# A change to a kernel

A Trainium2 kernel in raw Bass. Each change is traced through the code before it is run; then its result is given, and at the end why.

## The inputs

From the reference program:

~~~python
kernel_name = 'mk_decoder_preln_d1_seqx_r2_9893c3'
~~~

The reference program's inputs, by name, type and shape:

~~~text
x: float32 [8, 512, 512]
ctx_1024: float32 [8, 512, 512]
L0_attn_queries: float32 [4, 128, 512]
L0_attn_combiners: float32 [4, 512, 128]
L0_xattn_Wq: float32 [512, 512]
L0_xattn_bq: float32 [512]
L0_xattn_Wk: float32 [512, 512]
L0_xattn_bk: float32 [512]
L0_xattn_Wv: float32 [512, 512]
L0_xattn_bv: float32 [512]
L0_ffn_router_w: float32 [512, 16]
L0_ffn_router_b: float32 [16]
L0_ffn_w_gate: float32 [16, 512, 704]
L0_ffn_w_up: float32 [16, 512, 704]
L0_ffn_w_down: float32 [16, 704, 512]
L0_ffn_sw_gate: float32 [512, 704]
L0_ffn_sw_up: float32 [512, 704]
L0_ffn_sw_down: float32 [704, 512]
~~~

## The kernel

This version passes the check below. Parts that the changes do not touch are left out, as marked.

~~~python
from contextlib import ExitStack
import concourse.bass as bass
from concourse import mybir
F32 = mybir.dt.float32
F32R = mybir.dt.float32r
BF16 = mybir.dt.bfloat16
I32 = mybir.dt.int32
U32 = mybir.dt.uint32
U16 = mybir.dt.uint16
ALU = mybir.AluOpType
ACT = mybir.ActivationFunctionType
AX_X = mybir.AxisListType.X
P = 128
B, S, D = 8, 512, 512
NT = S // P
NC = D // P
H = NC
N = B * S
E, K, F = 16, 2, 704
CAP = -(-5 * N * K // (4 * E))
ET = CAP // P
NSLOT = E * ET
FC = -(-F // P)
FH = F - (FC - 1) * P
GU = 2 * (FC - 1) + 1
WC = GU + FC
PAD = CAP
EPS = 1e-5
SCALE = float(D) ** -0.5
BANKS = 8
ROWS = 98
XS = 3
WARM = 28
def three_pass(pe, out, parts, ready=None):
    last = None
    for c, (lh, ll, rh, rl) in enumerate(parts):
        if ready is not None:
            ready(c)
        for i, (left, right) in enumerate([(lh, rh), (lh, rl), (ll, rh)]):
            last = pe.matmul(out, left, right, start=(c == 0 and i == 0), stop=(c == len(parts) - 1 and i == 2))
    return last
def build(nc, a):
    Y = nc.dram_tensor("tokens_normed", (N + PAD, 2 * D), U16, kind="Internal").ap()
    slots = nc.dram_tensor("slots", (E * CAP, 2), F32, kind="Internal").ap()
    means = nc.dram_tensor("means", (B, S), F32, kind="Internal").ap()
    combiners = nc.dram_tensor("combiners_top", (P, H * H * P), F32, kind="Internal").ap()
    key_column = nc.dram_tensor("key_row", (D,), F32, kind="Internal").ap()
    with ExitStack() as ctx:
        def sb(name, shape, dt):
            return ctx.enter_context(nc.sbuf_tensor(name, shape, dt))
        base, _ = nc.bump_sbuf(ROWS * D * 4)
        placed = []
        def at(row, shape, dt=F32):
            placed.append(row)
            return nc.alloc_sbuf_tensor_at(f"buffer{len(placed)}", [P] + shape, dt, offset=base + int(row * D * 4))
        shared = {
            "ident": sb("ident", [P, P], F32),
            "slot_list": sb("slot_list", [P, NSLOT, 2], F32),
            "slots": slots,
            "means": means,
            "combiners": combiners,
            "key_column": key_column,
            "ps": [ctx.enter_context(nc.psum_tensor(f"ps{i}", [P, 512], F32)) for i in range(BANKS)],
        }
        attn = phase1(nc, ctx, a, Y, shared, at)
        phase2(nc, ctx, a, Y, shared, at, attn)
def phase1(nc, ctx, a, Y, shared, at):
    out = a["out"]
    ident, slot_list, slots = shared["ident"], shared["slot_list"], shared["slots"]
    means, key_column = shared["means"], shared["key_column"]
    combiners = shared["combiners"].rearrange("p (h n) -> p h n", h=H)
    ps = shared["ps"]
    def sb(name, shape, dt):
        return ctx.enter_context(nc.sbuf_tensor(name, shape, dt))
    def sem(name):
        return ctx.enter_context(nc.semaphore(name))
    BANK = {"Y1T": (0, 1, 2, 3), "V": (5, 6, 7, 4), "Q": (5, 6, 7, 4), "G": (1,),
            "T": (6, 7, 0, 1), "SC": (2, 3, 4, 5), "M": (7,), "PT": (0, 1, 2, 3), "A": (5, 6, 7, 0), "PV": (1, 2, 3, 4),
            "W": (2, 3, 4, 5), "LP": (6,), "LX": (7,), "X": (7,)}
    LATE = {"V2": 2, "V3": 3}
    BY_DMA = range(1, B - 1)
    COLUMN = {"INIT": 0, "INIT1": 1, "INIT2": 2, "INIT3": 3}
    def value_tiles(name, b):
        if name == "V":
            return range(NT) if b < B - 1 else [0, 1]
        return [LATE[name]] if name in LATE else []
    OTHER_BANK = {("V", B - 1): (4, 5, 6, 7), ("Q", B - 1): (6, 7, 0, 1), ("A", 0): (6, 7, 0, 1)}
    def bank_of(step, b, i=0):
        return ps[OTHER_BANK.get((step, b), BANK[step])[i]]
    s_mm = {k: ctx.enter_context(nc.semaphore(f"s_mm_{k}")) for k in BANK}
    s_ev = {k: ctx.enter_context(nc.semaphore(f"s_ev_{k}")) for k in BANK}
    def filled(eng, step, b, i=0):
        eng.wait_ge(s_mm[step], len(BANK[step]) * b + i + 1)
    def y1_filled(eng, b, c):
        eng.wait_ge(s_mm["Y1T"], NC * (b > 0) + c + 1)
    def drained(eng, step, b, i=0):
        if 0 <= b < B:
            eng.wait_ge(s_ev[step], len(BANK[step]) * b + i + 1)
    WH, WL = at(22, [NC, D], F32R), at(26, [NC, D], F32R)
    VWH, VWL = at(30, [NC, D], F32R), at(34, [NC, D], F32R)
    QT = at(0, [H, H, P])
    CT = at(4, [H, H * P])
# ... lines 103 to 110 left out
    before = sb("before", [P, P], BF16)
# ... lines 112 to 115 left out
    magic, flip = sb("magic", [P, NT], I32), sb("flip", [P, NT], I32)
# ... lines 117 to 122 left out
    G = at(12, [H * P])
    g_hi, g_lo = at(12, [H * P], F32R), at(43, [H * P], F32R)
    M = at(13, [H * P])
# ... lines 126 to 138 left out
    def halves(b, t):
        return halves_last[t] if b == B - 1 else halves_rows[t % 2]
    TOKEN_PLACE = (0, 1, 0, 2, 1, 2, 1, 2)
    def token_rows(places, shape, dt=F32):
        parts = [at(row, shape, dt) for row in places]
        return lambda b: parts[TOKEN_PLACE[b]]
    th, tl, tw = (token_rows((44, 57, 52), [NC, S], F32R), token_rows((40, 62, 84), [NC, S], F32R),
                  token_rows((40, 62, 84), [NC, S]))
    turned_places = [[at(row, [2 * NC, P], U16) for row in rows]
                     for rows in ((48, 49, 96, 97), (56, 61, 66, 52), (56, 61, 66, 94))]
    def turned(b, t):
        return turned_places[min(b, 2)][t]
    def token_halves(b, t):
        return tw(b)[:, :, t * P:(t + 1) * P].bitcast(U16).rearrange("p c (n two) -> p c n two", two=2)
# ... lines 153 to 155 left out
    def word_halves(t):
        return y1_words[:, :, t * P:(t + 1) * P].bitcast(U16).rearrange("p c (n two) -> p c n two", two=2)
    ph, pl = y1h, y1l
    P_BY_DMA = 2
    p_planes = [at(44 + t, [2, D], U16) for t in range(P_BY_DMA)]
    p_turned = [at(row, [2 * NC, P], U16) for row in (12, 43)]
    BY_PE = range(P_BY_DMA, NT)
    PE_COLS = slice(P_BY_DMA * P, S)
# ... lines 164 to 201 left out
    s_turn, s_ttop, s_tlow, s_th, s_tl = (sem(f"s_{k}") for k in ("turn", "ttop", "tlow", "th", "tl"))
# ... lines 203 to 215 left out
    def centre(eng, b):
        eng.wait_ge(s_xT, 16 * (b + 1))
        eng.wait_ge(s_mrow, 16 * (b + 1))
        by_tile = mean_row[:].rearrange("q (p t) -> q t p", t=NT)
        for c in range(NC):
            tokens = xT[:, c, :].rearrange("q (t p) -> q t p", t=NT)
            eng.tensor_tensor(tokens, tokens, by_tile, ALU.subtract).then_inc(s_centred, 1)
    def sync(sp):
        def load_x(b):
            if b >= XS:
                sp.wait_ge(s_out, 16 * (b - XS + 1))
            sp.dma_start(x[b % XS][:], a["x"][b].rearrange("(t p) d -> p t d", p=P)).then_inc(s_x[b % XS], 16)
        def load_transposed(b):
            sp.dma_start(xT[:], a["xT"][b].rearrange("(c p) n -> p c n", p=P)).then_inc(s_xT, 16)
        def load_context(b):
            sp.dma_start(craw[:], a["ctxT"][b].rearrange("(c p) k -> p c k", p=P)).then_inc(s_c, 16)
        for j in range(NC):
            rows = slice(j * P, (j + 1) * P)
            sp.dma_start(wq_raw[:, j, :], a["WqT"][rows, :]).then_inc(s_wqk[j], 16)
            sp.dma_start(wk_raw[:, j, :], a["WkT"][rows, :]).then_inc(s_wqk[j], 16)
            for t in range(2 * j, min(2 * j + 2, NT)):
                sp.dma_start(x[0][:, t, :], a["x"][0, t * P:(t + 1) * P, :]).then_inc(s_x0[t], 16)
        sp.dma_start(wv_raw[:], a["Wv"].rearrange("(c p) n -> p c n", p=P)).then_inc(s_wv, 16)
        def first_loads():
            load_context(0)
            sp.dma_start(wq_rows[:], a["Wq"].rearrange("(p c) d -> p c d", c=NC)).then_inc(s_wq_rows, 16)
            sp.dma_start(bk_row[:], a["bk"].partition_broadcast(P)).then_inc(s_wq_rows, 16)
            sp.dma_start(wk_rows[:], a["Wk"].rearrange("(c p) d -> p c d", p=P)).then_inc(s_wk_rows, 16)
            sp.dma_start(bq_row[:], a["bq"].partition_broadcast(P)).then_inc(s_wk_rows, 16)
            load_x(1)
            for dst, src in ((bv_all[:], a["bv"].partition_broadcast(P)), (rb_all[:], a["rb"].partition_broadcast(P)),
                             (rw[:], a["rw"].rearrange("(c p) e -> p c e", p=P))):
                sp.dma_start(dst, src).then_inc(s_small, 16)
        def step(name, b):
# ... lines 250 to 297 left out
            if name == "STORE":
                rows = slice(b * S, (b + 1) * S)
                sp.wait_ge(s_base, NT * (b + 1))
                sp.wait_ge(s_out, 16 * b)
                sp.dma_start(out[rows, :].rearrange("(t p) d -> p t d", p=P), x[b % XS][:]).then_inc(s_out, 16)
                for t in range(NT):
                    sp.wait_ge(s_halves, NT * b + t + 1)
# ... lines 305 to 315 left out
    def gpsimd(pool):
        n_pool = [0]
        def link(ins):
            n_pool[0] += 1
            ins.then_inc(s_pool, 1)
            pool.wait_ge(s_pool, n_pool[0])
        pool.memset(ones[:], 1.0).then_inc(s_const, 1)
# ... lines 323 to 333 left out
        for k in range(K):
            pool.iota(pairs[:, :, k, :, 0].bitcast(I32), [[S, B], [P, NT]], 0, 1).then_inc(s_const, 1)
        pool.memset(zeros[:], 0.0).then_inc(s_zero, 1)
        def fill_tables():
            pool.wait_ge(s_zero, 1)
            for dst, dt in ((Y, U16), (out, F32)):
                row = zeros[:].bitcast(dt)
                pool.dma_start(dst[N:N + PAD, :].rearrange("(t p) d -> p t d", p=P),
                               row.unsqueeze(1).to_broadcast([P, PAD // P, row.shape[1]])).then_inc(s_pad, 16)
            pool.memset(slot_list[:, :, 1], 0.0).then_inc(s_empty, 1)
            pool.iota(slot_list[:, :, 0].bitcast(I32), [[0, E], [1, ET]], N, ET).then_inc(s_empty, 1)
            pool.wait_ge(s_empty, 2)
            pool.dma_start(slots.rearrange("(e p t) k -> p e (t k)", e=E, t=ET),
                           slot_list[:].rearrange("p (e t) k -> p e (t k)", e=E)).then_inc(s_fill, 16)
        def step(name, b):
            if name == "MEAN":
# ... lines 350 to 360 left out
            if name == "QBIAS":
                pool.wait_ge(s_wk_rows, 32)
                pool.wait_ge(s_stat[1], 1)
                for c in range(NC):
                    pool.tensor_tensor(wk_rows[:, c, :], wk_rows[:, c, :], bq_row[:], ALU.mult).then_inc(s_biased, 1)
                pool.tensor_tensor(bq_row[:], bq_row[:], bk_row[:], ALU.mult).then_inc(s_biased, 1)
            if name == "C" and b >= 1:
                filled(pool, "SC", b - 1, NT - 1)
                for c in range(NC):
                    pool.wait_ge(s_ch, NC * b + c + 1)
                    pool.tensor_tensor(cl[:, c, :], craw[:, c, :], ch[:, c, :].bitcast(F32),
                                       ALU.subtract).then_inc(s_cl, 1)
            if name == "PV":
                if b == 0:
# ... lines 375 to 424 left out
        def copy(dst, src):
            return act.activation(dst, src, ACT.Copy)
        def normalise(k, dst, b, done):
            act.wait_ge(s_stat[k], b + 1)
            for t in range(NT):
                act.activation(dst[:, t, :], x[b % XS][:, t, :], ACT.Identity, bias=shift[k][:, t:t + 1],
                               scale=rstd[k][:, t:t + 1]).then_inc(done, 1)
        def normalise_x2(b):
            if b >= 1:
                act.wait_ge(s_halves, NT * b)
                act.wait_ge(s_base, NT * b)
            normalise(2, y2, b, s_y2)
        def p_top(b, t):
            act.wait_ge(s_p_turned[t], 16 * b)
            copy(word_halves(t)[:, :, :, 1], p_turned[t][:, 0:NC, :]).then_inc(s_p_top, 1)
        def p_hi(b, t):
            cols = slice(t * P, (t + 1) * P)
            act.wait_ge(s_p_top, P_BY_DMA * (b - 1) + t + 1)
            act.wait_ge(s_p_low, P_BY_DMA * (b - 1) + t + 1)
            copy(ph[:, :, cols], y1_words[:, :, cols]).then_inc(s_p_hi, 1)
# ... lines 445 to 564 left out
            def y1_words_of(t):
                act.wait_ge(s_y1_turned[t], 16 * b)
                copy(word_halves(t)[:, :, :, 1], y1_turned[t][:, 0:NC, :]).then_inc(s_top, 1)
                if t < 2:
                    copy(word_halves(t)[:, :, :, 0], y1_turned[t][:, NC:2 * NC, :]).then_inc(s_low_act, 1)
            def y1_hi(t):
                cols = slice(t * P, (t + 1) * P)
                act.wait_ge(s_top, NT * (b - 1) + t + 1)
                if t < 2:
                    act.wait_ge(s_low_act, 2 * (b - 1) + t + 1)
                else:
                    act.wait_ge(s_low_dve, 2 * (b - 1) + t - 1)
                copy(y1h[:, :, cols], y1_words[:, :, cols]).then_inc(s_y1h, 1)
            def value_hi(t):
                filled(act, "V", b, t)
                bank = bank_of("V", b, t)
                copy(vh[:, t, :], bank[:]).then_inc(s_vh, 1)
# ... lines 582 to 598 left out
    def vector(dve):
        n_dve = [0]
        def link(ins):
            n_dve[0] += 1
            ins.then_inc(s_dve, 1)
            dve.wait_ge(s_dve, n_dve[0])
        def inverse_deviation(k):
            link(dve.tensor_tensor(veps[:], mv[:, :, 1], eps_col[:].to_broadcast([P, NT]), ALU.add))
            link(dve.scalar_tensor_tensor(rstd[k][:].bitcast(I32), veps[:].bitcast(I32), 1, flip[:],
                                          ALU.logical_shift_right, ALU.bitwise_xor))
            link(dve.tensor_tensor(rstd[k][:].bitcast(I32), rstd[k][:].bitcast(I32), magic[:], ALU.add))
            for _ in range(3):
                link(dve.tensor_tensor(rt[:], rstd[k][:], rstd[k][:], ALU.mult))
                link(dve.scalar_tensor_tensor(rt[:], rt[:], -0.5, veps[:], ALU.mult, ALU.mult))
                link(dve.scalar_tensor_tensor(rstd[k][:], rt[:], 1.5, rstd[k][:], ALU.add, ALU.mult))
        def statistics(b, t):
            return dve.bn_stats(stats[:, t, :], x[b % XS][:, t, :])
# ... lines 616 to 632 left out
        def key_row_ready(b):
            dve.wait_ge(s_y1, NT * (b + 1))
            if b == 0:
                dve.wait_ge(s_key_row, 16)
            else:
                filled(dve, "PT", b - 1, NT - 1)
        def key_row_and_statistics(b, t):
            last = dve.tensor_tensor_reduce(krow_products[:, t, :], y[:, t, :], key_row[:], 1.0, 0.0,
                                            ALU.mult, ALU.add, krow[:, t:t + 1])
            if 0 < b < B - 1:
                if t == 0:
                    dve.wait_ge(s_x[(b + 1) % XS], 16 * ((b + 1) // XS + ((b + 1) % XS > 0)))
                last = statistics(b + 1, t)
            if t == NT - 1:
                link(last)
        def key_row_bias(b):
            if b == 0:
                dve.wait_ge(s_summed, NC + 1)
            dve.tensor_tensor(krow[:], krow[:], qbias[:, NC:NC + 1].to_broadcast([P, NT]), ALU.add)\
                .then_inc(s_krow, 1)
        def p_lo(b, t):
            cols = slice(t * P, (t + 1) * P)
            dve.wait_ge(s_p_hi, P_BY_DMA * (b - 1) + t + 1)
            dve.tensor_tensor(pl[:, :, cols], y1_words[:, :, cols], ph[:, :, cols].bitcast(F32), ALU.subtract)\
               .then_inc(s_p_lo, 1)
        dve.wait_ge(s_const, 8)
        def step(name, b):
# ... lines 660 to 696 left out
            if name == "A":
                for t in range(NT):
                    filled(dve, "A", b, t)
                    bank = bank_of("A", b, t)
                    dve.scalar_tensor_tensor(x[b % XS][:, t, :], bank[:], rstd[0][:, t:t + 1], x[b % XS][:, t, :],
                                             ALU.mult, ALU.add).then_inc(s_ev["A"], 1)
                    if b - 1 in BY_DMA and t in (0, NT - 1):
                        p_lo(b - 1, 0 if t == 0 else 1)
# ... lines 705 to 712 left out
            def residual(t):
                dve.wait_ge(s_vh, NT * b + t + 1)
                bank = bank_of("V", b, t)
                dve.tensor_tensor(vl[:, t, :], bank[:], vh[:, t, :].bitcast(F32), ALU.subtract)\
                    .then_inc(s_ev["V"], 1)
            if name == "V":
# ... lines 719 to 726 left out
                if b in BY_DMA:
# ... lines 728 to 731 left out
                    for t in range(NT):
                        cols = slice(t * P, (t + 1) * P)
                        dve.wait_ge(s_y1h, NC * b + t + 1)
                        dve.tensor_tensor(y1l[:, :, cols], y1_words[:, :, cols], y1h[:, :, cols].bitcast(F32),
                                          ALU.subtract).then_inc(s_ev["Y1T"], 1)
                        if t == 1:
                            residual(0)
# ... lines 739 to 760 left out
            if name == "G" and b >= 1:
# ... lines 762 to 765 left out
                bank = bank_of("G", b, 0)
                dve.tensor_tensor(g_lo[:], bank[:], g_hi[:].bitcast(F32), ALU.subtract).then_inc(s_ev["G"], 1)
            if name == "Q":
                for c in range(NC):
# ... lines 770 to 775 left out
            if name == "SC":
                dve.wait_ge(s_krow, b + 1)
                for t in range(NT):
# ... lines 779 to 782 left out
                    dve.tensor_scalar(nbias[:, t:t + 1], mr[:, t:t + 1], krow[:, t:t + 1], -SCALE,
                                      ALU.subtract, ALU.mult).then_inc(s_nb, 1)
            if name == "PT":
                if b in BY_DMA:
# ... lines 787 to 796 left out
            if name == "PV":
                drained(dve, "SC", b, NT - 1)
                link(dve.reciprocal(rinv[:], rsum[:]))
                for t in range(NT):
# ... lines 801 to 803 left out
                    dve.scalar_tensor_tensor(x[b % XS][:, t, :], bank[:], rinv[:, t:t + 1],
                                                   x[b % XS][:, t, :], ALU.mult, ALU.add).then_inc(s_ev["PV"], 1)
            if name == "LN2":
                drained(dve, "PV", b, NT - 1)
                deviations(2, b, s_y2)
            if name == "L1":
                filled(dve, "LX", b)
                bank = bank_of("LX", b)[:, 0:NT * 2 * E].rearrange("p (t m) -> p t m", m=2 * E)
                link(dve.tensor_tensor(lg[:], bank[:, :, 0:E], rb_all[:].unsqueeze(1).to_broadcast([P, NT, E]), ALU.add))
                dve.tensor_tensor(lg[:], bank[:, :, E:2 * E], lg[:], ALU.add).then_inc(s_ev["LX"], 1)
                drained(dve, "LX", b)
                dve.tensor_reduce(lmax[:], lg[:], AX_X, ALU.max, negate=True).then_inc(s_lg, 1)
            if name == "L2":
# ... lines 817 to 829 left out
                link(last)
                dve.tensor_tensor(picked[:], oh[:, 0], oh[:, 1], ALU.add).then_inc(s_pick, 1)
                link(dve.tensor_tensor(linv[:], top[:, :, 0], top[:, :, 1], ALU.add))
                link(dve.tensor_scalar(linv[:], linv[:], 1e-9, None, ALU.add))
# ... lines 834 to 860 left out
    def tensor(pe):
        def f32_group(out, pairs):
            for i, (left, right) in enumerate(pairs):
                last = pe.matmul(out, left, right, start=(i == 0), stop=(i == len(pairs) - 1))
            return last
        def transposes(step, b, src, c, tiles=range(NT)):
            for t in tiles:
                last = pe.transpose(bank_of(step, b, c)[:, t * P:(t + 1) * P], src[:, t, c * P:(c + 1) * P],
                                    ident[:])
            last.then_inc(s_mm[step], 1)
# ... lines 871 to 874 left out
        def scores(b, t):
            cols = slice(t * P, (t + 1) * P)
            ready = (lambda c: drained(pe, "Q", b, c)) if (b, t) == (B - 1, 0) else None
            three_pass(pe, bank_of("SC", b, t)[:], [(qh[:, c, cols], ql[:, c, cols], ch[:, c, :], cl[:, c, :])
                                                    for c in range(NC)], ready).then_inc(s_mm["SC"], 1)
        def step(name, b):
            if name in COLUMN:
                def product(j, c):
                    return pe.matmul(bank_of("W", b, c)[:], wq_raw[:, j, c * P:(c + 1) * P], wk_raw[:, j, :],
                                     start=(j == 0), stop=(j == NC - 1))
# ... lines 885 to 901 left out
            if name == "V" or name in LATE:
                for t in value_tiles(name, b):
# ... lines 904 to 906 left out
                    parts = [(ch[:, c, cols], cl[:, c, cols], VWH[:, c, :], VWL[:, c, :]) for c in range(NC)]
                    three_pass(pe, bank_of("V", b, t)[:], parts).then_inc(s_mm["V"], 1)
            if name == "Y1T" and b not in BY_DMA:
                pe.wait_ge(s_y1, NT * (b + 1))
# ... lines 911 to 914 left out
            if name == "Q":
# ... lines 916 to 919 left out
                for c in range(NC):
# ... lines 921 to 924 left out
                    ready = (lambda j: drained(pe, "Y1T", b, j)) if b in (0, B - 1) and c == 0 else None
                    three_pass(pe, bank_of("Q", b, c)[:], parts, ready).then_inc(s_mm["Q"], 1)
            if name == "LP":
                pe.wait_ge(s_tl, NT * (b + 1))
                drained(pe, "LP", b - 1)
                pe.wait_ge(s_rw, 2)
# ... lines 931 to 948 left out
            if name == "T":
# ... lines 950 to 957 left out
                for q in range(H):
# ... lines 959 to 961 left out
                    else:
                        ins = three_pass(pe, bank_of("T", b, q)[:],
                                         [(g_hi[:, cols], g_lo[:, cols], ct_hi[:, q, :], ct_lo[:, q, :])])
                    ins.then_inc(s_mm["T"], 1)
            if name == "SC":
                if b == B - 1:
# ... lines 968 to 1004 left out
                def probabilities_and_values(c):
                    drained(pe, "PT", b, c)
                    drained(pe, "V", b, c)
                if b < B - 1:
                    probabilities_and_values(NT - 1)
                else:
                    drained(pe, "PT", b, NT - 1)
                    drained(pe, "V", b, NT - 2)
                for t in range(NT):
                    cols = slice(t * P, (t + 1) * P)
                    ready = probabilities_and_values if (b, t) == (B - 1, 0) else None
                    if b in BY_DMA and t < P_BY_DMA:
                        pe.wait_ge(s_p_lo, P_BY_DMA * (b - 1) + t + 1)
                    three_pass(pe, bank_of("PV", b, t)[:], [(ph[:, c, cols], pl[:, c, cols], vh[:, c, :], vl[:, c, :])
                                                            for c in range(NT)], ready).then_inc(s_mm["PV"], 1)
        return step
    return {"sync": sync, "gpsimd": gpsimd, "scalar": scalar, "vector": vector, "tensor": tensor,
            "filled": filled, "drained": drained, "s_cl": s_cl, "s_krow": s_krow, "s_xb": s_xb, "s_base": s_base,
            "s_yout": s_yout, "s_out": s_out, "s_scat": s_scat, "s_turn": s_turn, "s_ttop": s_ttop, "s_tlow": s_tlow,
            "s_tl": s_tl, "th": th, "tl": tl}
def phase2(nc, ctx, a, Y, shared, at, attn):
    out = a["out"]
    slot_list, slots = shared["slot_list"], shared["slots"]
    filled, drained = attn["filled"], attn["drained"]
    RING = 22
    RAW = 6
    TMP = 3
    TURN_AT = RAW + 4
    def sem(name):
        return ctx.enter_context(nc.semaphore(name))
    ps = shared["ps"]
    gate_bank = [ps[0], ps[2]]
    up_bank = [ps[1], ps[3]]
    down_bank = [ps[4], ps[5]]
    wraw = [at(i, [D]) for i in range(RAW)]
    wh = [at(6 + 2 * i, [D], F32R) for i in range(RING)]
    wl = [at(7 + 2 * i, [D], F32R) for i in range(RING)]
    xn = at(57, [ET, 2 * D], U16)
    xp = [at(62 + t, [2 * NC, P], U16) for t in range(ET)]
    xh, xl, xw = at(52, [NC, CAP], F32R), at(84, [NC, CAP], F32R), at(84, [NC, CAP])
    hh, hl = at(68, [FC, CAP], F32R), at(75.5, [FC - 1, CAP], F32R)
    silu = [at(row, [512]) for row in (50, 67, 83)]
    ht = [at(row, [512]) for row in (96, 97, 51)]
    ost = at(89, [ET, D])
    IN_PSUM = [ps[6], ps[7]]
    def product_of(u):
        return IN_PSUM[u % 2] if units[u][0] >= B - 1 else ht[u % TMP]
    s_raw = [sem(f"t_raw{i}") for i in range(RAW)]
    s_wh, s_wl = sem("t_wh"), sem("t_wl")
    s_xg, s_xp, s_xtop, s_xlow = sem("t_xg"), sem("t_xp"), sem("t_xtop"), sem("t_xlow")
    s_xh, s_xl = sem("t_xh"), sem("t_xl")
    s_gu, s_silu, s_ht, s_hh, s_hl = sem("t_gu"), sem("t_silu"), sem("t_ht"), sem("t_hh"), sem("t_hl")
    s_down, s_ost = sem("t_down"), sem("t_ost")
    s_list = sem("t_list")
    s_add = [sem(f"t_add{i}") for i in range(ET)]
    groups = [(0, g, NT, g == B - 1) for g in range(B)] + [(1 + e, e, ET, True) for e in range(E)]
    NG = len(groups)
    tiles_of = [tiles for _, _, tiles, _ in groups]
    tiles_before = [sum(tiles_of[:g]) for g in range(NG + 1)]
    gathered = [sum(tiles for job, _, tiles, _ in groups[:g] if job > 0) for g in range(NG + 1)]
    def cuts(g):
        n = tiles_of[g] * P
        return [(0, n)] if n <= 512 else [(0, n // 2), (n // 2, n // 2)]
    units = [(g, c, j) for g in range(NG) for c in range(FC) for j in range(len(cuts(g)))]
    unit_no = {u: n for n, u in enumerate(units)}
    n_chunks = (1 + E) * WC
    FIRST = RING - RAW
    ahead = {"V": [("WEIGHTS", (0, 2))], "Q": [("WEIGHTS", (2, 6)), ("TURN", 0)], "SC": [("WEIGHTS", (6, 8))],
             "V3": [("TOK", 0), ("WEIGHTS", (8, FIRST)), ("TURN", 1)]}
# ... lines 1074 to 1112 left out
    def ring_slot_free(eng, n):
        if n < 4:
            filled(eng, "A", B - 1, NT - 1)
        elif n < 6:
            eng.wait_ge(attn["s_cl"], NC * B)
        elif n < 8:
            eng.wait_ge(attn["s_out"], 16 * (B - 2))
        elif n < 12:
            filled(eng, "Q", B - 1, NC - 1)
        elif n < 16:
            filled(eng, "V", B - 1, NT - 1)
        else:
            for stored in attn["s_yout"]:
                eng.wait_ge(stored, 16 * NT * B // 2)
            if n >= 17:
                eng.wait_ge(s_gu, unit_no[(2, FC - 1, 0)] + 1)
    RING_REST = [(3, 0), (3, 1), (3, 2), (3, 3), (4, 0)]
    def split_after(g, step):
        job, _, _, last = groups[g]
        if g == 0 and step == 3:
            return list(range(FIRST, WC))
        if (g, step) in RING_REST:
            return [WC + RING_REST.index((g, step))]
        if not last:
            return []
        done = range(GU, WC) if step == "down" else range(2 * step, min(2 * step + 2, GU))
        return [job * WC + i + RING for i in done if job * WC + i + RING < n_chunks]
    def wait_last_use(eng, n):
        job, i = divmod(n, WC)
        g = B - 1 + job
        if i < GU:
            eng.wait_ge(s_gu, unit_no[(g, i // 2, len(cuts(g)) - 1)] + 1)
        else:
            eng.wait_ge(s_down, tiles_before[g + 1])
    def adds_of(g, t):
        return sum(tiles > t for tiles in tiles_of[:g])
    def rows_of(c):
        return P if c < FC - 1 else FH
    def tail(g):
        after = tiles_of[g + 1] if g + 1 < NG and groups[g + 1][0] > 0 else 0
        surplus = max(after - tiles_of[g], 0)
        for t in range(tiles_of[g]):
            for x in [t] if t < tiles_of[g] - 2 or not surplus else range(t + (t > tiles_of[g] - 2), t + 1 + surplus):
                if x < after:
                    yield "x", g + 1, x
            yield "down", g, t
    def halves_of(t):
        return xw[:, :, t * P:(t + 1) * P].bitcast(U16).rearrange("p c (n two) -> p c n two", two=2)
    def expert_tokens_free(eng, g):
        eng.wait_ge(s_gu, unit_no[(g - 1, FC - 1, len(cuts(g - 1)) - 1)] + 1)
    def sync(sp):
        step = attn["sync"](sp)
        def turn_tokens(g):
            sp.wait_ge(s_xg, 16 * gathered[g + 1])
            if gathered[g]:
                sp.wait_ge(s_xtop, gathered[g])
                sp.wait_ge(s_xlow, gathered[g])
            for t in range(ET):
                sp.dma_start_transpose(xp[t][:], xn[:, t, :]).then_inc(s_xp, 16)
        def load_tokens(g):
            if g == 1:
                filled(sp, "SC", B - 1, NT - 1)
                filled(sp, "V", B - 1, NT - 1)
            else:
                sp.wait_ge(attn["s_ttop"], NT * g)
                sp.wait_ge(attn["s_tlow"], NT * g)
                sp.wait_ge(s_gu, unit_no[(g - 2, FC - 1, 0)] + 1)
            step("TURN", g)
        def load_weights(n):
            if n >= RAW:
                sp.wait_ge(s_wl, n - RAW + 1)
            elif n == 0:
                filled(sp, "M", B - 1)
            job, i = divmod(n, WC)
            sp.dma_start(wraw[n % RAW][:], a["wts"][job, :, i * D:(i + 1) * D]).then_inc(s_raw[n % RAW], 16)
        for name, b in order:
            if name == "RAW":
                for n in range(RAW):
                    load_weights(n)
            elif name == "WEIGHTS":
                for n in range(*b):
                    load_weights(n + RAW)
            elif (name, b) == ("TURN", 1):
                load_tokens(1)
            else:
                step(name, b)
        for stored in attn["s_yout"]:
            sp.wait_ge(stored, 16 * NT * B // 2)
        sp.wait_ge(attn["s_out"], 16 * B)
        for g in range(2, B):
            load_tokens(g)
            if g == 5:
                for n in range(RING, RING + RAW):
                    load_weights(n)
        sp.wait_ge(attn["s_scat"], 16 * K * NT * B)
        sp.dma_start(slot_list[:].rearrange("p (e t) k -> p e (t k)", e=E),
                     slots.rearrange("(e p t) k -> p e (t k)", e=E, t=ET)).then_inc(s_list, 16)
        for n in range(RING, n_chunks):
            job, i = divmod(n - RING, WC)
            if i == (0 if job == 0 else TURN_AT) and job < E:
                turn_tokens(B + job)
            if n >= RING + RAW:
                load_weights(n)
        sp.wait_ge(attn["s_out"], 16 * B)
    def gpsimd(pool):
        step = attn["gpsimd"](pool)
        def split(n):
            pool.wait_ge(s_wh, n + 1)
            pool.tensor_tensor(wl[n % RING][:], wraw[n % RAW][:], wh[n % RING][:].bitcast(F32),
                               ALU.subtract).then_inc(s_wl, 1)
        def rows_at(e, t):
            return bass.IndirectOffsetOnAxis(ap=slot_list[:, e * ET + t, 0:1].bitcast(U32), axis=0)
        def gather(g):
            if g == B:
                pool.wait_ge(s_gu, unit_no[(B - 2, FC - 1, 0)] + 1)
            else:
                pool.wait_ge(s_xp, 16 * gathered[g])
            for t in range(ET):
                pool.indirect_dma_start(xn[:, t, :], None, Y[:, :], rows_at(groups[g][1], t),
                                        bounds_check=N + PAD - 1).then_inc(s_xg, 16)
        for name, b in order:
            if name == "WEIGHTS":
                for n in range(*b):
                    split(n)
            elif name not in ("RAW",):
                step(name, b)
        for g, (job, part, tiles, last) in enumerate(groups):
            if g >= B and g + 1 < NG:
                gather(g + 1)
            if g == B - 1:
                for stored in attn["s_yout"]:
                    pool.wait_ge(stored, 16 * NT * B // 2)
                pool.wait_ge(s_list, 16)
                gather(B)
            for c in range(FC):
                for n in split_after(g, c):
                    split(n)
                if (g, c) in scatter_after:
                    step("SCATTER", scatter_after[g, c])
            for t in range(tiles):
                pool.wait_ge(s_ost, tiles_before[g] + t + 1)
                if job == 0:
                    pool.wait_ge(attn["s_out"], 16 * (part + 1))
                    pool.dma_start(out[part * S + t * P:part * S + (t + 1) * P, :], ost[:, t, :],
                                   accum_op=ALU.add).then_inc(s_add[t], 16)
                    continue
                if t == 0:
                    for i in range(ET):
                        pool.wait_ge(s_add[i], 16 * adds_of(g, i))
                pool.indirect_dma_start(out[:, :], rows_at(part, t), ost[:, t, :], None,
                                        bounds_check=N + PAD - 1, compute_op=ALU.add).then_inc(s_add[t], 16)
            for n in split_after(g, "down"):
                split(n)
        for i in range(ET):
            pool.wait_ge(s_add[i], 16 * adds_of(NG, i))
    def scalar(act):
        step = attn["scalar"](act)
        def copy(dst, src):
            return act.activation(dst, src, ACT.Copy)
        def split(n):
            act.wait_ge(s_raw[n % RAW], 16 * (n // RAW + 1))
            if n >= RING:
                wait_last_use(act, n - RING)
            else:
                ring_slot_free(act, n)
            copy(wh[n % RING][:], wraw[n % RAW][:]).then_inc(s_wh, 1)
        def x_top(g, t):
            copy(halves_of(t)[:, :, :, 1], xp[t][:, 0:NC, :]).then_inc(s_xtop, 1)
        def x_hi(g, t):
            cols = slice(t * P, (t + 1) * P)
            n = gathered[g] + t
            act.wait_ge(s_xtop, n + 1)
            act.wait_ge(s_xlow, n + 1)
            copy(xh[:, :, cols], xw[:, :, cols]).then_inc(s_xh, 1)
        def h_hi(u):
            g, c, j = units[u]
            first, n = cuts(g)[j]
            act.wait_ge(s_ht, u + 1)
            copy(hh[0:rows_of(c), c, first:first + n], product_of(u)[0:rows_of(c), 0:n]).then_inc(s_hh, 1)
        for name, b in order:
            if name == "WEIGHTS":
                for n in range(*b):
                    split(n)
            elif name not in ("RAW",):
                step(name, b)
        act.wait_ge(attn["s_xb"], NT * B)
        for g in range(NG):
            for c in range(FC):
# ... lines 1301 to 1335 left out
    def vector(dve):
        step = attn["vector"](dve)
        def x_low(g, t):
            dve.tensor_copy(halves_of(t)[:, :, :, 0], xp[t][:, NC:2 * NC, :]).then_inc(s_xlow, 1)
        def x_lo(g, t):
            n = gathered[g] + t
            dve.wait_ge(s_xh, n + 1)
            cols = slice(t * P, (t + 1) * P)
            dve.tensor_tensor(xl[:, :, cols], xw[:, :, cols], xh[:, :, cols].bitcast(F32), ALU.subtract)\
                .then_inc(s_xl, 1)
        def h_lo(u):
            g, c, j = units[u]
            first, n = cuts(g)[j]
            rows = rows_of(c)
            lo = hl[:, c] if c < FC - 1 else hh[FH:P, c]
            dve.wait_ge(s_hh, u + 1)
            dve.tensor_tensor(lo[:, first:first + n], product_of(u)[0:rows, 0:n],
                              hh[0:rows, c, first:first + n].bitcast(F32), ALU.subtract).then_inc(s_hl, 1)
        for name, b in order:
            if name not in ("RAW", "WEIGHTS"):
                step(name, b)
        for g, (job, part, _, _) in enumerate(groups):
            for c in range(FC):
                for j, (first, n) in enumerate(cuts(g)):
                    u = unit_no[(g, c, j)]
                    depth = len(IN_PSUM) if g >= B - 1 else TMP
                    if u >= depth:
                        dve.wait_ge(s_hl, u - depth + 1)
                    dve.wait_ge(s_silu, u + 1)
                    rows = slice(0, P) if c < FC - 1 else slice(FH, 2 * FH)
                    dve.tensor_tensor(product_of(u)[0:rows_of(c), 0:n], up_bank[u % 2][rows, 0:n],
                                      silu[u % TMP][0:rows_of(c), 0:n], ALU.mult).then_inc(s_ht, 1)
                    if u > unit_no[(g, 0, 0)]:
                        h_lo(u - 1)
                    if c == FC - 1 and j == len(cuts(g)) - 1:
                        h_lo(u)
                    for name, b in router.get((g, c), []):
                        step(name, b)
            for what, gx, t in tail(g):
                if what == "x":
                    if t == 0:
                        dve.wait_ge(s_xp, 16 * gathered[gx + 1])
                        expert_tokens_free(dve, gx)
                        x_low(gx, t)
                    if t + 1 < ET:
                        x_low(gx, t + 1)
                    x_lo(gx, t)
                    continue
                n = tiles_before[g] + t
                dve.wait_ge(s_down, n + 1)
                if n == 0:
                    dve.wait_ge(attn["s_out"], 16 * B)
                if adds_of(g, t):
                    dve.wait_ge(s_add[t], 16 * adds_of(g, t))
                if job == 0:
                    dve.tensor_copy(ost[:, t, :], down_bank[n % 2][:]).then_inc(s_ost, 1)
                else:
                    if n == tiles_before[B]:
                        dve.wait_ge(s_list, 16)
                    gate = slot_list[:, part * ET + t, 1:2]
                    dve.tensor_scalar(ost[:, t, :], down_bank[n % 2][:], gate, None, ALU.mult).then_inc(s_ost, 1)
    def tensor(pe):
        step = attn["tensor"](pe)
        for name, b in order:
            if name not in ("RAW", "WEIGHTS"):
                step(name, b)
        for g, (job, _, tiles, _) in enumerate(groups):
            base = job * WC
            if job == 0:
                pe.wait_ge(attn["s_tl"], NT * (g + 1))
                x_hi, x_lo = attn["th"](g), attn["tl"](g)
            else:
                pe.wait_ge(s_xl, gathered[g + 1])
                x_hi, x_lo = xh, xl
            for c in range(FC):
                for j, (first, n) in enumerate(cuts(g)):
                    u = unit_no[(g, c, j)]
                    if u >= 2:
                        pe.wait_ge(s_ht, u - 1)
                    else:
                        drained(pe, "PV", B - 1, 2 * u)
                    cols = slice(first, first + n)
                    chunks = ([(gate_bank, 2 * c)] if c < FC - 1 else []) + [(up_bank, min(2 * c + 1, GU - 1))]
                    for bank, i in chunks:
                        m = base + i
                        pe.wait_ge(s_wl, m + 1)
                        ins = three_pass(pe, bank[u % 2][:, 0:n], [
                            (wh[m % RING][:, d * P:(d + 1) * P], wl[m % RING][:, d * P:(d + 1) * P],
                             x_hi[:, d, cols], x_lo[:, d, cols]) for d in range(NC)])
                    ins.then_inc(s_gu, 1)
                    for name, b in router.get((g, c), []):
                        step(name, b)
            for what, gx, t in tail(g):
                if what == "x":
                    continue
                n = tiles_before[g] + t
                if n >= 2:
                    pe.wait_ge(s_ost, n - 1)
                cols = slice(t * P, (t + 1) * P)
                for c in range(FC):
                    m = base + GU + c
                    if t == 0:
                        pe.wait_ge(s_wl, m + 1)
                        pe.wait_ge(s_hl, unit_no[(g, c, len(cuts(g)) - 1)] + 1)
                    wh_c, wl_c = wh[m % RING], wl[m % RING]
                    passes = [(hh[:, c, cols], wh_c[:]), (hh[:, c, cols], wl_c[:])]
                    if c < FC - 1:
                        passes.append((hl[:, c, cols], wh_c[:]))
                    for i, (left, right) in enumerate(passes):
                        ins = pe.matmul(down_bank[n % 2][:], left, right, start=(c == 0 and i == 0),
                                        stop=(c == FC - 1 and i == len(passes) - 1))
                ins.then_inc(s_down, 1)
    block = ctx.enter_context(nc.Block())
    block.sync(sync)
    block.gpsimd(gpsimd)
    block.scalar(scalar)
    block.vector(vector)
    block.tensor(tensor)
def kernel(x, ctx_1024, L0_attn_queries, L0_attn_combiners, L0_xattn_Wq, L0_xattn_bq, L0_xattn_Wk, L0_xattn_bk,
           L0_xattn_Wv, L0_xattn_bv, L0_ffn_router_w, L0_ffn_router_b, L0_ffn_w_gate, L0_ffn_w_up, L0_ffn_w_down,
           L0_ffn_sw_gate, L0_ffn_sw_up, L0_ffn_sw_down):
    import numpy as np
    import concourse.bacc as bacc
    from concourse.bass_utils import run_bass_kernel_spmd
    def chunks(gate, up, down):
        j = gate.shape[0]
        full = (FC - 1) * P
        g = gate.reshape(j, NC, P, F)
        u = up.reshape(j, NC, P, F)
        pairs = np.stack([g[..., :full].reshape(j, NC, P, FC - 1, P), u[..., :full].reshape(j, NC, P, FC - 1, P)], 4)
        pairs = pairs.transpose(0, 2, 3, 4, 1, 5).reshape(j, P, (GU - 1) * D)
        mixed = np.concatenate([g[..., full:], u[..., full:]], 3).transpose(0, 2, 1, 3).reshape(j, P, D)
        d = np.concatenate([down, down[:, F - FH:]], 1).reshape(j, FC, P, D).transpose(0, 2, 1, 3)
        return np.concatenate([pairs, mixed, d.reshape(j, P, FC * D)], 2)
    q = np.asarray(L0_attn_queries).reshape(H, P, H, P)
    c = np.asarray(L0_attn_combiners).reshape(H, H, P, P)
    gate, up, down, sgate, sup, sdown = (np.asarray(w) for w in (
        L0_ffn_w_gate, L0_ffn_w_up, L0_ffn_w_down, L0_ffn_sw_gate, L0_ffn_sw_up, L0_ffn_sw_down))
# ... lines 1474 to 1487 left out
    args = {k: nc.dram_tensor(f"in_{k}", v.shape, F32, kind="ExternalInput").ap() for k, v in arrays.items()}
    args["out"] = nc.dram_tensor("out_tokens", (N + PAD, D), F32, kind="ExternalOutput").ap()
# ... lines 1490 to 1493 left out
~~~

## The check

Each version is built for the chip and then run in the instruction-level simulator with its race detector on. The run must end, and the outputs must be finite and agree with the reference within bounds. A version can fail by a data race, a semaphore race, a deadlock, NaN or inf, wrong values, a read of memory that it has not written, or a refusal by the build. The simulator fills memory that was never written with NaN and refuses most reads of bytes that still belong to an earlier tile.

## Change 1, to the kernel above

~~~diff
--- before.py
+++ after.py
@@ -54,6 +54,7 @@
             placed.append(row)
             return nc.alloc_sbuf_tensor_at(f"buffer{len(placed)}", [P] + shape, dt, offset=base + int(row * D * 4))
         shared = {
+            "half_rows": sb("half_rows", [P, 2], I32),
             "ident": sb("ident", [P, P], F32),
             "slot_list": sb("slot_list", [P, NSLOT, 2], F32),
             "slots": slots,
@@ -1021,7 +1022,7 @@
     return {"sync": sync, "gpsimd": gpsimd, "scalar": scalar, "vector": vector, "tensor": tensor,
             "filled": filled, "drained": drained, "s_cl": s_cl, "s_krow": s_krow, "s_xb": s_xb, "s_base": s_base,
             "s_yout": s_yout, "s_out": s_out, "s_scat": s_scat, "s_turn": s_turn, "s_ttop": s_ttop, "s_tlow": s_tlow,
-            "s_tl": s_tl, "th": th, "tl": tl}
+            "s_tl": s_tl, "th": th, "tl": tl, "flip": flip}
 def phase2(nc, ctx, a, Y, shared, at, attn):
     out = a["out"]
     slot_list, slots = shared["slot_list"], shared["slots"]
@@ -1055,7 +1056,8 @@
     s_xh, s_xl = sem("t_xh"), sem("t_xl")
     s_gu, s_silu, s_ht, s_hh, s_hl = sem("t_gu"), sem("t_silu"), sem("t_ht"), sem("t_hh"), sem("t_hl")
     s_down, s_ost = sem("t_down"), sem("t_ost")
-    s_list = sem("t_list")
+    s_list, s_rows = sem("t_list"), sem("t_rows")
+    half_rows = shared["half_rows"]
     s_add = [sem(f"t_add{i}") for i in range(ET)]
     groups = [(0, g, NT, g == B - 1) for g in range(B)] + [(1 + e, e, ET, True) for e in range(E)]
     NG = len(groups)
@@ -1146,6 +1148,8 @@
             eng.wait_ge(s_down, tiles_before[g + 1])
     def adds_of(g, t):
         return sum(tiles > t for tiles in tiles_of[:g])
+    def column_parts(g, t):
+        return [slice(0, D // 2), slice(D // 2, D)] if (g, t) == (NG - 1, ET - 1) else [slice(0, D)]
     def rows_of(c):
         return P if c < FC - 1 else FH
     def tail(g):
@@ -1259,12 +1263,19 @@
                 if t == 0:
                     for i in range(ET):
                         pool.wait_ge(s_add[i], 16 * adds_of(g, i))
-                pool.indirect_dma_start(out[:, :], rows_at(part, t), ost[:, t, :], None,
-                                        bounds_check=N + PAD - 1, compute_op=ALU.add).then_inc(s_add[t], 16)
+                for i, part_cols in enumerate(column_parts(g, t)):
+                    pool.wait_ge(s_ost, tiles_before[g] + t + i + 1)
+                    parts = len(column_parts(g, t))
+                    if parts > 1:
+                        pool.wait_ge(s_rows, 2)
+                    rows = rows_at(part, t) if parts == 1 else bass.IndirectOffsetOnAxis(
+                        ap=half_rows[:, i:i + 1].bitcast(U32), axis=0)
+                    pool.indirect_dma_start(out.rearrange("n (h d) -> (n h) d", h=parts), rows, ost[:, t, part_cols], None,
+                                            bounds_check=parts * (N + PAD) - 1, compute_op=ALU.add).then_inc(s_add[t], 16)
             for n in split_after(g, "down"):
                 split(n)
         for i in range(ET):
-            pool.wait_ge(s_add[i], 16 * adds_of(NG, i))
+            pool.wait_ge(s_add[i], 16 * (adds_of(NG, i) + len(column_parts(NG - 1, i)) - 1))
     def scalar(act):
         step = attn["scalar"](act)
         def copy(dst, src):
@@ -1382,18 +1393,26 @@
                     x_lo(gx, t)
                     continue
                 n = tiles_before[g] + t
-                dve.wait_ge(s_down, n + 1)
                 if n == 0:
                     dve.wait_ge(attn["s_out"], 16 * B)
                 if adds_of(g, t):
                     dve.wait_ge(s_add[t], 16 * adds_of(g, t))
                 if job == 0:
+                    dve.wait_ge(s_down, n + 1)
                     dve.tensor_copy(ost[:, t, :], down_bank[n % 2][:]).then_inc(s_ost, 1)
                 else:
                     if n == tiles_before[B]:
                         dve.wait_ge(s_list, 16)
+                        numbers = slot_list[:, (E - 1) * ET + ET - 1, 0:1].bitcast(I32)
+                        dve.tensor_tensor(half_rows[:, 0:1], numbers, numbers, ALU.add).then_inc(s_rows, 1)
+                        dve.wait_ge(s_rows, 1)
+                        dve.tensor_tensor(half_rows[:, 1:2], half_rows[:, 0:1], attn["flip"][:, 0:1], ALU.subtract)\
+                           .then_inc(s_rows, 1)
                     gate = slot_list[:, part * ET + t, 1:2]
-                    dve.tensor_scalar(ost[:, t, :], down_bank[n % 2][:], gate, None, ALU.mult).then_inc(s_ost, 1)
+                    for i, cols in enumerate(column_parts(g, t)):
+                        dve.wait_ge(s_down, n + i + 1)
+                        dve.tensor_scalar(ost[:, t, cols], down_bank[(n + i) % 2][:, cols], gate, None, ALU.mult)\
+                           .then_inc(s_ost, 1)
     def tensor(pe):
         step = attn["tensor"](pe)
         for name, b in order:
@@ -1432,19 +1451,22 @@
                 if n >= 2:
                     pe.wait_ge(s_ost, n - 1)
                 cols = slice(t * P, (t + 1) * P)
-                for c in range(FC):
-                    m = base + GU + c
-                    if t == 0:
-                        pe.wait_ge(s_wl, m + 1)
-                        pe.wait_ge(s_hl, unit_no[(g, c, len(cuts(g)) - 1)] + 1)
-                    wh_c, wl_c = wh[m % RING], wl[m % RING]
-                    passes = [(hh[:, c, cols], wh_c[:]), (hh[:, c, cols], wl_c[:])]
-                    if c < FC - 1:
-                        passes.append((hl[:, c, cols], wh_c[:]))
-                    for i, (left, right) in enumerate(passes):
-                        ins = pe.matmul(down_bank[n % 2][:], left, right, start=(c == 0 and i == 0),
-                                        stop=(c == FC - 1 and i == len(passes) - 1))
-                ins.then_inc(s_down, 1)
+                for i, part_cols in enumerate(column_parts(g, t)):
+                    if i > 0:
+                        pe.wait_ge(s_ost, n + i - 1)
+                    for c in range(FC):
+                        m = base + GU + c
+                        if t == 0:
+                            pe.wait_ge(s_wl, m + 1)
+                            pe.wait_ge(s_hl, unit_no[(g, c, len(cuts(g)) - 1)] + 1)
+                        wh_c, wl_c = wh[m % RING], wl[m % RING]
+                        passes = [(hh[:, c, cols], wh_c[:, part_cols]), (hh[:, c, cols], wl_c[:, part_cols])]
+                        if c < FC - 1:
+                            passes.append((hl[:, c, cols], wh_c[:, part_cols]))
+                        for k, (left, right) in enumerate(passes):
+                            ins = pe.matmul(down_bank[(n + i) % 2][:, part_cols], left, right, start=(c == 0 and k == 0),
+                                            stop=(c == FC - 1 and k == len(passes) - 1))
+                    ins.then_inc(s_down, 1)
     block = ctx.enter_context(nc.Block())
     block.sync(sync)
     block.gpsimd(gpsimd)
~~~

### Trace

1. Hunks, in the diff's order.
 - `shared` gains `half_rows`, [P, 2] I32, ahead of `ident`.
 - Phase 1's returned dictionary gains `flip`.
 - Phase 2 gains semaphore `t_rows` and the name `half_rows`.
 - `column_parts(g, t)` gives two 256-column slices for (NG-1, ET-1) and one full slice otherwise.
 - Pool: the expert scatter loops over the parts, views `out` as `(n h) d`, and takes its offsets from `half_rows` when there are two parts. The final `s_add` waits change.
 - Vector: the `s_down` wait moves, two integer instructions fill `half_rows`, and the gate multiply loops over the parts.
 - Tensor: the down projection loops over the parts, using bank `down_bank[(n + i) % 2]`.

2. Constants. CAP = 5·4096·2/64 = 640, so ET = 5 and NSLOT = 80. `groups` has 8 entries of 4 tiles and 16 of 5, so NG = 24, `tiles_before[8]` = 32, `tiles_before[23]` = 107 and the total is 112. The split tile is g = 23, t = 4, n = 111, with job 16 and part 15.

3. Space. `half_rows` adds 8 bytes per partition, before any padding. The total cannot be formed because many allocations are left out. The large `at` buffers start from `base`, which is bumped before `half_rows`, so their offsets do not move. The transpose destinations that are printed (`turned_places`, `p_turned`, `xp`) come from `at` and keep their alignment. One more semaphore is added, against the 256 on the core, of which some are reserved.

4. Tensor, ordinary trips. For n = 0 or n = 32 there is one slice, 0:512, with i = 0. The bank is `down_bank[n % 2]`, the flags have the same conditions with `k` for the inner index, and there is one `s_down` increment. This is the old code. The new `i` does not disturb the `t == 0` waits, and `k` shadows nothing that is read afterwards.

5. Tensor, last trip. At n = 111, part 0 uses bank 1, `ps[5]`, columns 0:256. The wait `pe.wait_ge(s_ost, n - 1)` asks for 110. Tile 109 was the last in that bank, and its drain is the 110th increment.
 Part 1 uses (112) % 2 = 0, `ps[4]`, columns 256:512. Can it overwrite tile 110 before Vector reads it? `pe.wait_ge(s_ost, n + i - 1)` asks for 111, and the 111th increment is tile 110's drain. That closes it.
 Each part starts its own group in its own bank, with `start=(c == 0 and k == 0)`. The Trainium skill's PSUM page says a first matmul clears the written bits of the whole bank, and no other group is open in either bank. The flag on part 1 therefore harms nothing.

6. Do Vector and Tensor ever meet in one bank? While Vector reads `ps[5]` for part 0, Tensor writes `ps[4]`. Vector's part 1 read waits for `s_down` ≥ n + 1 + 1 = 113, which part 1's final matmul raises. Part 0 waits for 112. The same slice index is used on both sides, so the unwritten halves are never read.

7. Moved `s_down` wait. In the job 0 branch it stands directly before `tensor_copy`. In the expert branch it stands before each `tensor_scalar`. The `s_out`, `s_add` and `s_list` waits now come before it. Could this add a cycle? Vector had to pass all of these before its write in either order, and Tensor's progress on the next tile still needs `s_ost`. No increment that those waits count needs a Vector instruction between the old and new positions of the `s_down` wait.

8. `half_rows` contents. At g = 8, t = 0, n = 32 = `tiles_before[B]`, Vector waits for `s_list` 16 and reads slot column (15)·5 + 4 = 79. The scatter would have used `rows_at(15, 4)`, which is also column 79. `numbers` is bitcast to I32, as the `iota` into that field was, so 2r is formed from integers. The largest r is 4735, and 2r + 1 = 9471 is far below 2^24, where the skill says Vector integer arithmetic is exact. The inputs start at partition 0, so the two-quadrant hang does not arise.

9. The second instruction reads the first's result. The skill warns that the drain does not make a same-engine read safe. `dve.wait_ge(s_rows, 1)` stands between them, after `.then_inc(s_rows, 1)`. The second raises the count to 2.

10. Does `flip` hold -1? Its fill is left out. The printed use is `ALU.logical_shift_right, ALU.bitwise_xor` with `flip`, then an add of `magic`. That forms a constant minus the shifted bits, as an all-ones word gives. With -1, column 1 is 2r + 1. `flip` comes from `sb` in the outer stack, not from a reused `at` row, and the printed lines never rewrite it. Vector used it for every deviation after `dve.wait_ge(s_const, 8)`. The value is an inference from its use.

11. Pool offsets. For the last tile the loop waits for `s_ost` 107 + 4 + i + 1 = 112, then 113, matching Vector's two increments. It also waits for `s_rows` 2, so both columns are complete before either is read. The view `out.rearrange("n (h d) -> (n h) d", h=2)` is [9472, 256], and row 2r + i starts at r·512 + 256·i, the intended half. The bound is 2·4736 - 1 = 9471. The source `ost[:, 4, part_cols]` is [128, 256]. With one part the view is [4736, 512] with the old bound.

12. Concurrent accumulates. The two halves write disjoint columns. Earlier groups are finished by the `t == 0` waits on every `s_add`. Within an expert the empty-slot rows N + t + 5p are distinct. Vector writes columns 256:512 of `ost` while the first DMA may read 0:256, so these bytes do not overlap either.

13. `s_add[4]` counts. Before group 23, 15 expert groups give 240, and Vector waits for that before writing `ost[:, 4]`. The last tile adds two increments of 16, for 272. The final wait is 16·(16 + 2 - 1) = 272; the other indices have one part and keep their old values. No intermediate wait falls between 240 and 272, so either half finishing first cannot release anything. Of the `s_add` waits, only this final one covers the halves.

14. Names and buffer life. In Pool, `i` is reused only after the wait loop ends, and `part` remains the expert number beside `parts` and `part_cols`. The hidden scalar lines may wait on `s_down`, but the extra increment comes after every earlier tile, and no later group overwrites `hh`, `hl` or the ring.

15. Forecast. No fault was found. The riskiest new access is the second-half scatter through `half_rows[:, 1:2]`; its ordering is closed by `pool.wait_ge(s_rows, 2)` and its data by the `s_ost` wait for 113. What remains open is the hidden fill of `flip` and how the builder scales an offset over a rearranged view. The change is expected to pass.

Verdict before the run: it passes the check (chance of passing: 86 in 100).

### Result

The version passed the check. It also gave the right result on a Trainium2 chip.

## Why change 1 passed

A near version was refused by the build:

~~~text
AssertionError: indirect_dma_start: the indexed AP [[512, 4736], [1, 256]] (in_ when in_offset is given, out when out_offset is given) must be contiguous. The chip reads each indexed row at base + index * (product of the sizes after the offset axis) and ignores the AP's strides. Index a contiguous view instead, for example flatten the tensor and multiply the indices by the real row stride.
  line 1500, in kernel: build(nc, args)
  line 66, in build: phase2(nc, ctx, a, Y, shared, at, attn)
  line 1460, in phase2: block.gpsimd(gpsimd)
  line 1266, in gpsimd: pool.indirect_dma_start(out[:, part_cols], rows_at(part, t), ost[:, t, part_cols], None,
~~~

From that version to this one:

~~~diff
--- before.py
+++ after.py
@@ -55,4 +55,5 @@
             return nc.alloc_sbuf_tensor_at(f"buffer{len(placed)}", [P] + shape, dt, offset=base + int(row * D * 4))
         shared = {
+            "half_rows": sb("half_rows", [P, 2], I32),
             "ident": sb("ident", [P, P], F32),
             "slot_list": sb("slot_list", [P, NSLOT, 2], F32),
@@ -1022,5 +1023,5 @@
             "filled": filled, "drained": drained, "s_cl": s_cl, "s_krow": s_krow, "s_xb": s_xb, "s_base": s_base,
             "s_yout": s_yout, "s_out": s_out, "s_scat": s_scat, "s_turn": s_turn, "s_ttop": s_ttop, "s_tlow": s_tlow,
-            "s_tl": s_tl, "th": th, "tl": tl}
+            "s_tl": s_tl, "th": th, "tl": tl, "flip": flip}
 def phase2(nc, ctx, a, Y, shared, at, attn):
     out = a["out"]
@@ -1056,5 +1057,6 @@
     s_gu, s_silu, s_ht, s_hh, s_hl = sem("t_gu"), sem("t_silu"), sem("t_ht"), sem("t_hh"), sem("t_hl")
     s_down, s_ost = sem("t_down"), sem("t_ost")
-    s_list = sem("t_list")
+    s_list, s_rows = sem("t_list"), sem("t_rows")
+    half_rows = shared["half_rows"]
     s_add = [sem(f"t_add{i}") for i in range(ET)]
     groups = [(0, g, NT, g == B - 1) for g in range(B)] + [(1 + e, e, ET, True) for e in range(E)]
@@ -1264,6 +1266,11 @@
                 for i, part_cols in enumerate(column_parts(g, t)):
                     pool.wait_ge(s_ost, tiles_before[g] + t + i + 1)
-                    pool.indirect_dma_start(out[:, part_cols], rows_at(part, t), ost[:, t, part_cols], None,
-                                            bounds_check=N + PAD - 1, compute_op=ALU.add).then_inc(s_add[t], 16)
+                    parts = len(column_parts(g, t))
+                    if parts > 1:
+                        pool.wait_ge(s_rows, 2)
+                    rows = rows_at(part, t) if parts == 1 else bass.IndirectOffsetOnAxis(
+                        ap=half_rows[:, i:i + 1].bitcast(U32), axis=0)
+                    pool.indirect_dma_start(out.rearrange("n (h d) -> (n h) d", h=parts), rows, ost[:, t, part_cols], None,
+                                            bounds_check=parts * (N + PAD) - 1, compute_op=ALU.add).then_inc(s_add[t], 16)
             for n in split_after(g, "down"):
                 split(n)
@@ -1397,4 +1404,9 @@
                     if n == tiles_before[B]:
                         dve.wait_ge(s_list, 16)
+                        numbers = slot_list[:, (E - 1) * ET + ET - 1, 0:1].bitcast(I32)
+                        dve.tensor_tensor(half_rows[:, 0:1], numbers, numbers, ALU.add).then_inc(s_rows, 1)
+                        dve.wait_ge(s_rows, 1)
+                        dve.tensor_tensor(half_rows[:, 1:2], half_rows[:, 0:1], attn["flip"][:, 0:1], ALU.subtract)\
+                           .then_inc(s_rows, 1)
                     gate = slot_list[:, part * ET + t, 1:2]
                     for i, cols in enumerate(column_parts(g, t)):
~~~

The split of the last expert tile could most easily have broken at the scatter. A column half of `out` cannot be indexed by row directly: the near version passed `out[:, part_cols]`, an access pattern `[[512, 4736], [1, 256]]`, and the build refused it. The message gives the deciding rule: the chip reads each indexed row at base + index × (product of the sizes after the offset axis) and ignores strides. With 256 columns, index r would address r·256 rather than r·512.

This version indexes the contiguous view `out.rearrange("n (h d) -> (n h) d", h=parts)`, of [9472, 256] for two parts, with `half_rows` holding 2r and 2r + 1. Row 2r + i then starts at r·512 + i·256, which is the wanted half. The bound `parts * (N + PAD) - 1` becomes 9471.

The offsets are ordered by `pool.wait_ge(s_rows, 2)`. The data are ordered by the `s_ost` waits for 112 and 113, and Tensor's second half by `pe.wait_ge(s_ost, n + i - 1)` for 111. The final wait on `s_add[4]` is 16·(16 + 2 - 1) = 272, the sum of all its increments.

The trace in hindsight. Step 11 decided it: the rearranged view, row 2r + i and the bound. Step 10 inferred from its use that `flip` holds -1, its fill being left out; the right result agrees. Step 14 rested on hidden scalar lines. Step 12 showed distinct rows within an expert only for the empty-slot pattern N + t + 5p: the routed rows are not printed, and the step says nothing of them. Step 15's open doubt, how an offset scales over a rearranged view, is settled by the message's rule together with the correct result on the chip; that result also supports the `flip` value. The trace did not name the contiguity rule, which is why the view is needed at all.

To carry over. When an indirect DMA is split by columns, check that the indexed pattern is a contiguous view, and that the indices and the bounds check are scaled by the same factor as its rows.
